# Final layernorm, residual add and output store regrouped per batch and overlapped with the last expert pair

A Trainium2 kernel in raw Bass, reviewed for correctness before it was run.

## The reference

~~~python
import numpy as np
import jax
import jax.numpy as jnp
def _softmax(x, axis=-1):
    return jax.nn.softmax(x, axis=axis)
def _gelu(x):
    return jax.nn.gelu(x, approximate=True)
def _silu(x):
    return jax.nn.silu(x)
def _sigmoid(x):
    return jax.nn.sigmoid(x)
def _layernorm(x, axis=-1, eps=1e-05):
    m = jnp.mean(x, axis=axis, keepdims=True)
    v = jnp.var(x, axis=axis, keepdims=True)
    return (x - m) / jnp.sqrt(v + eps)
def _scatter_add(tgt, idx, src, axis=0):
    return tgt.at[idx].add(src)
def _segment_sum(src, seg, n):
    return jax.ops.segment_sum(src, seg, n)
kernel_name = 'mk_sandwich_d1_jaxref_r8_905c07'
def setup_inputs(seed: int=0):
    np.random.seed(seed)
    _w = jnp.asarray
    def _L0_attn_setup():
        import jax, jax.numpy as jnp
        import numpy as np
        import math
        EMBED_DIM = 256
        N_HEADS = 16
        HEAD_DIM = EMBED_DIM // N_HEADS
        THETA_BASE = 10000.0
        def _rope_freqs(seq_len):
            i = jnp.arange(HEAD_DIM // 2, dtype=jnp.float32)
            inv_freq = 1.0 / THETA_BASE ** (2.0 * i / HEAD_DIM)
            pos = jnp.arange(seq_len, dtype=jnp.float32)
            th = jnp.outer(pos, inv_freq)
            return (jnp.cos(th), jnp.sin(th))
        def _rope(t, cos, sin):
            b, h, s, d = t.shape
            tr = t.reshape(b, h, s, d // 2, 2)
            x0, x1 = (tr[..., 0], tr[..., 1])
            r0 = x0 * cos - x1 * sin
            r1 = x0 * sin + x1 * cos
            return jnp.stack([r0, r1], axis=-1).reshape(b, h, s, d)
        key = jax.random.key(seed)
        k1, k2, k3 = jax.random.split(key, 3)
        B, S = (2, 256)
        x = jax.random.normal(k1, (B, S, EMBED_DIM), jnp.float32)
        scale = EMBED_DIM ** (-0.5)
        Wqkv = jax.random.normal(k2, (EMBED_DIM, 3 * EMBED_DIM), jnp.float32) * scale
        Wo = jax.random.normal(k3, (EMBED_DIM, EMBED_DIM), jnp.float32) * scale
        return {'x': x, 'Wqkv': Wqkv, 'Wo': Wo}
    _L0_attn_in = _L0_attn_setup()
    def _L0_ffn_setup():
        import jax, jax.numpy as jnp
        import numpy as np
        E = 32
        K = 8
        H = 256
        F = 96
        B, S = (1, 128)
        def _moe(x, wg, w1, v1, w2):
            T = x.shape[0]
            logits = x @ wg.T
            scores = jax.nn.softmax(logits, axis=-1)
            weights, idx = jax.lax.top_k(scores, K)
            weights = weights / jnp.sum(weights, axis=-1, keepdims=True)
            flat_e = idx.reshape(-1)
            flat_t = jnp.repeat(jnp.arange(T), K)
            flat_w = weights.reshape(-1)
            order = jnp.argsort(flat_e)
            e_s = flat_e[order]
            t_s = flat_t[order]
            w_s = flat_w[order]
            group_sizes = jnp.bincount(e_s, length=E).astype(jnp.int32)
            xs = x[t_s]
            g = jax.lax.ragged_dot(xs, w1, group_sizes)
            u = jax.lax.ragged_dot(xs, v1, group_sizes)
            h = jax.nn.silu(g) * u
            ys = jax.lax.ragged_dot(h, w2, group_sizes)
            out = jnp.zeros((T, x.shape[1]), x.dtype).at[t_s].add(ys * w_s[:, None])
            return out
        key = jax.random.key(seed)
        k0, k1, k2, k3, k4 = jax.random.split(key, 5)
        scale = 0.02
        return {'hidden_states': jax.random.normal(k0, (B, S, H), jnp.float32), 'wg': jax.random.normal(k1, (E, H), jnp.float32) * scale, 'w1': jax.random.normal(k2, (E, H, F), jnp.float32) * scale, 'v1': jax.random.normal(k3, (E, H, F), jnp.float32) * scale, 'w2': jax.random.normal(k4, (E, F, H), jnp.float32) * scale}
    _L0_ffn_in = _L0_ffn_setup()
    _d = {'L0_attn_x': _L0_attn_in['x'], 'L0_attn_Wqkv': _L0_attn_in['Wqkv'], 'L0_attn_Wo': _L0_attn_in['Wo'], 'L0_ffn_wg': _L0_ffn_in['wg'], 'L0_ffn_w1': _L0_ffn_in['w1'], 'L0_ffn_v1': _L0_ffn_in['v1'], 'L0_ffn_w2': _L0_ffn_in['w2']}
    _x0 = _d['L0_attn_x']
    _d['L0_attn_x'] = jax.random.normal(jax.random.fold_in(jax.random.key(seed), 1), (4, 512, 256), dtype=_x0.dtype)
    del _x0
    return _d
def reference(L0_attn_x, L0_attn_Wqkv, L0_attn_Wo, L0_ffn_wg, L0_ffn_w1, L0_ffn_v1, L0_ffn_w2):
    def _L0_attn_ref(x, Wqkv, Wo):
        import jax, jax.numpy as jnp
        import numpy as np
        import math
        EMBED_DIM = 256
        N_HEADS = 16
        HEAD_DIM = EMBED_DIM // N_HEADS
        THETA_BASE = 10000.0
        def _rope_freqs(seq_len):
            i = jnp.arange(HEAD_DIM // 2, dtype=jnp.float32)
            inv_freq = 1.0 / THETA_BASE ** (2.0 * i / HEAD_DIM)
            pos = jnp.arange(seq_len, dtype=jnp.float32)
            th = jnp.outer(pos, inv_freq)
            return (jnp.cos(th), jnp.sin(th))
        def _rope(t, cos, sin):
            b, h, s, d = t.shape
            tr = t.reshape(b, h, s, d // 2, 2)
            x0, x1 = (tr[..., 0], tr[..., 1])
            r0 = x0 * cos - x1 * sin
            r1 = x0 * sin + x1 * cos
            return jnp.stack([r0, r1], axis=-1).reshape(b, h, s, d)
        B, S, E = x.shape
        H, D = (N_HEADS, E // N_HEADS)
        qkv = x @ Wqkv
        q, k, v = jnp.split(qkv, 3, axis=-1)
        heads = lambda t: t.reshape(B, S, H, D).transpose(0, 2, 1, 3)
        q, k, v = (heads(q), heads(k), heads(v))
        cos, sin = _rope_freqs(S)
        q = _rope(q, cos, sin)
        k = _rope(k, cos, sin)
        scores = jnp.einsum('bhqd,bhkd->bhqk', q, k) / math.sqrt(D)
        causal = jnp.tril(jnp.ones((S, S), dtype=bool))
        scores = jnp.where(causal, scores, -jnp.inf)
        attn = jax.nn.softmax(scores, axis=-1)
        op = jnp.einsum('bhqk,bhkd->bhqd', attn, v)
        op = op.transpose(0, 2, 1, 3).reshape(B, S, E)
        return op @ Wo
    def _L0_ffn_ref(hidden_states, wg, w1, v1, w2):
        import jax, jax.numpy as jnp
        import numpy as np
        E = 32
        K = 8
        H = 256
        F = 96
        B, S = (1, 128)
        def _moe(x, wg, w1, v1, w2):
            T = x.shape[0]
            logits = x @ wg.T
            scores = jax.nn.softmax(logits, axis=-1)
            weights, idx = jax.lax.top_k(scores, K)
            weights = weights / jnp.sum(weights, axis=-1, keepdims=True)
            flat_e = idx.reshape(-1)
            flat_t = jnp.repeat(jnp.arange(T), K)
            flat_w = weights.reshape(-1)
            order = jnp.argsort(flat_e)
            e_s = flat_e[order]
            t_s = flat_t[order]
            w_s = flat_w[order]
            group_sizes = jnp.bincount(e_s, length=E).astype(jnp.int32)
            xs = x[t_s]
            g = jax.lax.ragged_dot(xs, w1, group_sizes)
            u = jax.lax.ragged_dot(xs, v1, group_sizes)
            h = jax.nn.silu(g) * u
            ys = jax.lax.ragged_dot(h, w2, group_sizes)
            out = jnp.zeros((T, x.shape[1]), x.dtype).at[t_s].add(ys * w_s[:, None])
            return out
        Bb, Ss, Hh = hidden_states.shape
        x = hidden_states.reshape(Bb * Ss, Hh)
        out = _moe(x, wg, w1, v1, w2)
        return out.reshape(Bb, Ss, Hh)
    x = L0_attn_x
    x = x + _layernorm(_L0_attn_ref(_layernorm(x, axis=-1), L0_attn_Wqkv, L0_attn_Wo), axis=-1)
    x = x + _layernorm(_L0_ffn_ref(_layernorm(x, axis=-1), L0_ffn_wg, L0_ffn_w1, L0_ffn_v1, L0_ffn_w2), axis=-1)
    return x
_drawn_inputs = setup_inputs
def setup_inputs(seed=0):
    import zlib
    import numpy as np
    out = dict(_drawn_inputs(seed))
    spreads = {}
    factors = {}
    for name, (base, spread) in spreads.items():
        noise = np.random.default_rng([zlib.crc32(name.encode()), seed]).standard_normal(out[name].shape)
        drawn = base * np.exp(spread * noise) if base else spread * noise
        out[name] = jnp.asarray(drawn.astype(out[name].dtype))
    for name, factor in factors.items():
        out[name] = (out[name] * factor).astype(out[name].dtype)
    return out
~~~

## The kernel before

This version passed the check below.

Parts that the change does not touch are left out, as marked.

~~~python
import concourse.bass as bass
from concourse import mybir
from contextlib import ExitStack
F32 = mybir.dt.float32
F32R = mybir.dt.float32r
BF16 = mybir.dt.bfloat16
ACTF = mybir.ActivationFunctionType
ALU = mybir.AluOpType
AXX = mybir.AxisListType.X
P = 128
BATCHES, SEQ, EMB = 4, 512, 256
TOKENS = BATCHES * SEQ
TILES = TOKENS // P
QT = SEQ // P
KC = EMB // P
HEADS, HD = 16, 16
HALF = HEADS // 2
LOADS = 16 * 9
ROWS = 4 * HD + 2
VW = HD + 1
EXPERTS, TOPK, FF = 32, 8, 96
CHUNKS = TOKENS // 512
EPS = 1e-5
PAIR_BANKS = [[(0, 3, 0)], [(0, 2, 0), (0, 0, 384)], [(0, 1, 0), (1, 1, 256)], [(1, 3, 0)], [(1, 2, 0), (1, 0, 384)]]
NPAIR = HALF // 2
NC = len(PAIR_BANKS) * NPAIR
KPLACE = {(h, 3 - r): (w, col) for w, bank in enumerate(PAIR_BANKS) for h, r, col in bank}
RING = 2 * len(PAIR_BANKS)
CLOSE_AT = {1: 0, 2: 0, 3: 1, 4: 1, 5: 2, 6: 3, 7: 4, 8: 5, 9: 5, 10: 6, 11: 7, 12: 7, 13: 8}
PROJECT_AT = {0: 0, 1: 0, 2: 1, 3: 1, 4: 2, 5: 3, 6: 3, 7: 4}
# ... lines 31 to 41 left out
def build(nc, x, wqkv, wo, wgT, w13, w2, ident, mask, rope, out):
    ctx = ExitStack()
    with ctx:
        def sb(name, shape, dt=F32):
            return ctx.enter_context(nc.sbuf_tensor(name, shape, dt))
        def sem(name):
            return ctx.enter_context(nc.semaphore(name))
        def f32(ap):
            return ap.bitcast(F32)
        qk_dram = nc.dram_tensor("qk_dram", (2, P, 4, SEQ), F32).ap()
        max_dram = nc.dram_tensor("max_dram", (2, QT, 2, HALF, P), F32).ap()
        xt = sb("xt", [P, TILES, EMB])
        x2T = sb("x2T", [P, KC, TOKENS])
        gates = sb("gates", [P, TILES, EXPERTS])
        half = sb("half", [P, QT])
        ph1 = ExitStack()
        ph1.__enter__()
        def sb1(name, shape, dt=F32):
            return ph1.enter_context(nc.sbuf_tensor(name, shape, dt))
# ... lines 61 to 110 left out
        xl = sb("xl", [P, KC, TOKENS], F32R)
        acc = sb("acc", [P, TILES, EMB])
        w13f = sb("w13f", [P, 2, KC, 2 * FF])
        w2f = sb("w2f", [FF, 2, EMB])
# ... lines 115 to 121 left out
        hidl = sb("hidl", [FF, 4, 512], F32R)
        fin_stat = sb("fin_stat", [P, TILES, 6])
        fin_mv = sb("fin_mv", [P, TILES, 2])
        fin_var = sb("fin_var", [P, TILES])
        fin_rstd = sb("fin_rstd", [P, TILES])
        ybuf = sb("ybuf", [P, TILES, EMB])
        bank = [ctx.enter_context(nc.psum_tensor(f"bank{n}", [P, 512], F32)) for n in range(8)]
        SCORE, WEIGH, OB, QK, XT, VB = (0, 1), (2, 3), 4, 5, 6, 7
# ... lines 130 to 191 left out
        down_psum = sem("down_psum")
        acc_done = sem("acc_done")
        fin_bn = sem("fin_bn"); fin_mean = sem("fin_mean"); fin_eps = sem("fin_eps")
        fin_scale = sem("fin_scale"); fin_norm = sem("fin_norm"); fin_ready = sem("fin_ready")
        s_out = sem("s_out")
        s_spare = sem("s_spare")
        block = ctx.enter_context(nc.Block())
        UNITS = 2 * CHUNKS
        EPAIRS = EXPERTS // 2
        def alone(engine):
            engine.sem_inc(s_spare, 1)
        @block.sync
        def _(sp):
            sp.dma_start(xt[:, 0:QT, :], x[0].rearrange("(t p) e -> p t e", p=P)).then_inc(s_x, 16)
            sp.dma_start(wqkv_sb[:], wqkv.rearrange("(c p) n -> p c n", p=P)).then_inc(s_const, 16)
            sp.dma_start(ident_f[:], ident).then_inc(s_const, 16)
# ... lines 208 to 210 left out
            sp.dma_start(wg_sb[:], wgT.rearrange("(c p) n -> p c n", p=P)).then_inc(s_const, 16)
            for b in range(1, BATCHES):
                sp.wait_ge(s_x, 16 * b)
                sp.dma_start(xt[:, b * QT:(b + 1) * QT, :],
                             x[b].rearrange("(t p) e -> p t e", p=P)).then_inc(s_x, 16)
            sp.wait_ge(s_ones, 7)
            def spill(b):
                for i in range(QT):
                    t = QT * b + i
                    for c, part, ready in ((0, qkTh, qkTh_ready), (1, qkTl, qkTl_ready)):
                        sp.wait_ge(ready, t + 1)
                        alone(sp)
                        sp.dma_start(qk_dram[c, :, :, i * P:(i + 1) * P], f32(part[:])).then_inc(s_spill, 16)
                    sp.wait_ge(s_spill, 32 * t + 32)
                    alone(sp)
            def load_stacks(b, f):
                u = 2 * b + f
                wait(sp, weigh_psum, (u - 2) * NC + NC)
                alone(sp)
                sp.dma_start(f32(qs[f][4 * HD:ROWS]), zeros.unsqueeze(1).broadcast_to([2, HALF, SEQ])
                             ).then_inc(s_load, 16)
                for stack, w, cuts in ((qs[f], f, (0, 1, 0, 1)), (ks[f], 2 + f, (0, 0, 1, 1))):
                    for r, c in enumerate(cuts):
                        sp.dma_start(f32(stack[r * HD:(r + 1) * HD]),
                                     qk_dram[c, :, w, :].rearrange("(a d) t -> d a t", d=HD)).then_inc(s_load, 16)
                sp.wait_ge(s_load, LOADS * u + LOADS)
                alone(sp)
            def load_maxima(b, f):
                u = 2 * b + f
                sp.wait_ge(maxT_ready, u + 1)
                alone(sp)
                sp.dma_start(max_dram[f].rearrange("i c a t -> (i c a) t"), maxT[f * P // 2:(f + 1) * P // 2]).then_inc(s_max_out, 16)
                sp.wait_ge(s_max_out, 16 * u + 16)
                alone(sp)
                sp.dma_start(f32(qs[f][4 * HD:ROWS]).rearrange("c a (i t) -> c a i t", i=QT),
                             max_dram[f].rearrange("i c a t -> c a i t")).then_inc(s_max_in, 16)
                sp.wait_ge(s_max_in, 16 * u + 16)
                alone(sp)
            spill(0)
            load_stacks(0, 0)
            load_maxima(0, 0)
            load_stacks(0, 1)
            load_maxima(0, 1)
            with sp.Fori(0, BATCHES - 1) as b:
                spill(b + 1)
                for f in range(2):
                    load_stacks(b + 1, f)
                    load_maxima(b + 1, f)
            sp.wait_ge(gates_ready, TILES)
            def load_expert(e, slot):
                sp.dma_start(w13f[:, slot], w13[bass.ds(e, 1)].rearrange("o (c p) n -> p (o c) n", p=P)
                             ).then_inc(w_load[slot], 16)
                sp.dma_start(w2f[:, slot], w2[bass.ds(e, 1)].rearrange("o f n -> f (o n)")
                             ).then_inc(w_load[slot], 16)
            load_expert(0, 0)
            load_expert(1, 1)
            with sp.Fori(0, EPAIRS - 1) as ep:
                for slot in range(2):
                    sp.wait_ge(w_split, 2 * ep + slot + 1)
                    load_expert(2 * ep + 2 + slot, slot)
            for t in range(TILES):
                sp.wait_ge(fin_ready, t + 1)
                sp.dma_start(out[t // QT, (t % QT) * P:(t % QT + 1) * P, :], ybuf[:, t, :]).then_inc(s_out, 16)
            sp.wait_ge(s_out, 16 * TILES)
        @block.gpsimd
        def _(pool):
            for k, (buffer, value) in enumerate((
                    (maxhl[:], 0.0), (oT[:], 0.0), (f32(ks[0][4 * HD:ROWS]), 1.0), (f32(ks[1][4 * HD:ROWS]), 1.0),
                    (vs[:], 0.0), (vs[:, 0, :, :, 0::2, HD], 1.0), (vs[:, 1, :, :, 0::2, HD], 1.0))):
                if k:
                    pool.wait_ge(s_ones, k)
                nc.gpsimd.memset(buffer, value).then_inc(s_ones, 1)
            pool.wait_ge(s_prep, 1)
            def project(b, i, step):
                t = b * QT + i
                if step == 5:
                    pool.wait_ge(rope_parts, t + 1)
                    nc.gpsimd.tensor_tensor(rope_cos[:], rope_cos[:], rope_sin[:], ALU.add).then_inc(rope_done, 1)
            def close(b, i, step):
                T, r = b * QT + i, i % 2
                if step == 5:
                    pool.wait_ge(post_eps, T + 1)
                    nc.gpsimd.tensor_tensor(post_rstd[:, r:r + 1], post_var[:, r:r + 1], half[:, 0:1], ALU.pow
                                            ).then_inc(post_scale, 1)
                    pool.wait_ge(y_norm, T + 1)
                    tile = xt[:, bass.ds(T, 1), :].rearrange("p o e -> p (o e)")
                    nc.gpsimd.tensor_tensor(tile, tile, y_sb[:, r], ALU.add).then_inc(x1_ready, 1)
                if step == 7:
                    pool.wait_ge(post2_eps, T + 1)
                    nc.gpsimd.tensor_tensor(post_rstd[:, r:r + 1], post_var[:, r:r + 1], half[:, 0:1], ALU.pow
                                            ).then_inc(post2_scale, 1)
            def project_batch_norm(b):
                pool.wait_ge(ln1_eps, b + 1)
                nc.gpsimd.tensor_tensor(ln1_rstd[:], ln1_var[:], half[:], ALU.pow).then_inc(ln1_scale, 1)
            def slot(b, f, side_project, side_close, before):
                for pos in range(NC):
                    if pos == 0 and side_project is not None:
                        project_batch_norm(side_project)
                    if side_project is not None:
                        for i, s in project_steps(pos):
                            project(side_project, i, s)
                    if side_close is not None:
                        for i, s in close_steps(pos):
                            close(side_close, i, s)
            project_batch_norm(0)
            for i in range(QT):
                project(0, i, 5)
            slot(0, 0, None, None, None)
            with pool.Fori(0, BATCHES - 1) as b:
                slot(b, 1, b + 1, None, (b, 0, NPAIR - 1))
                slot(b + 1, 0, None, b, (b, 1, NPAIR - 1))
            slot(BATCHES - 1, 1, None, None, (BATCHES - 1, 0, NPAIR - 1))
            for pos in range(NC):
                for i, s in close_steps(pos):
                    close(BATCHES - 1, i, s)
            pool.wait_ge(gates_ready, TILES)
            def weights(ep, slot):
                e = 2 * ep + slot
                pool.wait_ge(w_load[slot], 32 * ep + 32)
                alone(pool)
                nc.gpsimd.tensor_copy(w13h[:, slot], w13f[:, slot]).then_inc(wh_made, 1)
                nc.gpsimd.tensor_copy(w2h[:, slot], w2f[:, slot]).then_inc(wh_made, 1)
                pool.wait_ge(wh_made, 2 * e + 2)
                nc.gpsimd.tensor_tensor(w13l[:, slot], w13f[:, slot], f32(w13h[:, slot]), ALU.subtract)
                nc.gpsimd.tensor_tensor(w2l[:, slot], w2f[:, slot], f32(w2h[:, slot]), ALU.subtract
                                        ).then_inc(w_split, 1)
            def hidden_low(ep, n):
                u = UNITS * ep + n
                pool.wait_ge(hidh_ready, u + 1)
                nc.gpsimd.tensor_tensor(hidl[:, n % 4], hid[:, n % 2], f32(hidh[:, n % 4]), ALU.subtract
                                        ).then_inc(hidl_ready, 1)
            weights(0, 0)
            weights(0, 1)
            hidden_low(0, 0)
            hidden_low(0, 1)
            with pool.Fori(0, EPAIRS - 1) as ep:
                for n in range(2, UNITS + 2):
                    hidden_low(ep + n // UNITS, n % UNITS)
                    if n == 5:
                        pool.wait_ge(down_psum, UNITS * ep + CHUNKS)
                        weights(ep + 1, 0)
                pool.wait_ge(down_psum, UNITS * ep + UNITS)
                weights(ep + 1, 1)
            for n in range(2, UNITS):
                hidden_low(EPAIRS - 1, n)
            for t in range(TILES):
                pool.wait_ge(fin_eps, t + 1)
                nc.gpsimd.tensor_tensor(fin_rstd[:, t:t + 1], fin_var[:, t:t + 1], half[:, 0:1], ALU.pow
                                        ).then_inc(fin_scale, 1)
                pool.wait_ge(fin_norm, t + 1)
                nc.gpsimd.tensor_tensor(ybuf[:, t, :], ybuf[:, t, :], xt[:, t, :], ALU.add
                                        ).then_inc(fin_ready, 1)
        @block.scalar
        def _(act):
            act.sem_inc(exp_done, 2)
            def project(b, i, step):
                t = b * QT + i
                if step == 2:
                    act.wait_ge(xnT_psum, t + 1)
                    wait(act, qkv_psum, t)
                    nc.scalar.copy(xnT[:], bank[XT][:, 0:EMB].rearrange("p (c n) -> p c n", c=KC)
                                   ).then_inc(xnT_ready, 1)
                if step == 4:
                    act.wait_ge(qkv_psum, t + 1)
                    if i == 0:
                        wait(act, v_ready, 4 * b)
                    nc.scalar.copy(v_stage[:, i], bank[VB][:, 0:EMB].rearrange("p (h d) -> p h d", h=HEADS)
                                   ).then_inc(v_staged, 1)
                if step == 7:
                    act.wait_ge(qkT_psum, t + 1)
                    wait(act, s_spill, 32 * t)
                    nc.scalar.copy(qkTh[:], bank[SCORE[i % 2]][:, :].rearrange("p (w n) -> p w n", w=4)
                                   ).then_inc(qkTh_ready, 1)
            def place_v(b, f):
                act.wait_ge(v_staged, QT * b + QT)
                if not isinstance(b, int):
                    act.wait_ge(pv_psum, 2 * (2 * b + f - 1) * NPAIR + 4)
                for h in range(2):
                    nc.scalar.copy(vs[:, f, :, :, 2 * h, 0:HD], v_stage[:, :, f * HALF + h:(f + 1) * HALF:2]
                                   ).then_inc(v_ready, 1)
            def maxima_out(b, f):
                u = 2 * b + f
                act.wait_ge(maxT_psum, u + 1)
                wait(act, s_max_out, 16 * u)
                rows = slice(f * P // 2, (f + 1) * P // 2)
                nc.scalar.copy(maxT[rows], bank[SCORE[0]][rows, 0:P]).then_inc(maxT_ready, 1)
            def close(b, i, step):
                T, r = b * QT + i, i % 2
                if step == 2:
                    act.wait_ge(attnT_psum, T + 2)
                    nc.scalar.copy(attnT[:, r], bank[QK][:, 0:EMB].rearrange("p (c n) -> p c n", c=KC)
                                   ).then_inc(attnT_ready, 1)
                if step == 9:
                    act.wait_ge(xn2T_psum, T + 1)
                    xn2T = bank[XT][:, 0:EMB].rearrange("p (c n) -> p c n", c=KC)
                    nc.scalar.copy(x2T_tile[:, r], xn2T)
                    nc.scalar.copy(x2T[:, :, bass.ds(T * P, P)], xn2T).then_inc(x2T_ready, 1)
                if step == 11:
                    act.wait_ge(router_psum, T + 1)
                    nc.scalar.copy(logits[:, r], bank[XT][:, EMB:EMB + EXPERTS]).then_inc(logits_ready, 1)
                if step == 13:
                    act.wait_ge(negtop_ready, T + 1)
                    nc.scalar.activation(expl[:, r], logits[:, r], ACTF.Exp, bias=negtop[:, r:r + 1]
                                         ).then_inc(expl_ready, 1)
            def exponentials(b, f, c):
                u = 2 * b + f
# ... lines 417 to 451 left out
            slot(0, 0, None, None, None)
            with act.Fori(0, BATCHES - 1) as b:
                slot(b, 1, b + 1, None, (b, 0, NPAIR - 1))
                slot(b + 1, 0, None, b, (b, 1, NPAIR - 1))
            slot(BATCHES - 1, 1, None, None, (BATCHES - 1, 0, NPAIR - 1))
            copy_transposed(BATCHES - 1, 1, NPAIR - 1)
            for pos in range(NC):
                for i, s in close_steps(pos):
                    close(BATCHES - 1, i, s)
            act.wait_ge(gates_ready, TILES)
            for c in range(KC):
                nc.scalar.copy(xh[:, c], x2T[:, c]).then_inc(xh_cut, 1)
            def unit(ep, n):
                u = UNITS * ep + n
                act.wait_ge(gu_psum, u + 1)
                nc.scalar.activation(silu[:, n % 2], bank[n % 2][0:FF, :], ACTF.Silu).then_inc(silu_ready, 1)
                act.wait_ge(hid_ready, u + 1)
                nc.scalar.copy(hidh[:, n % 4], hid[:, n % 2]).then_inc(hidh_ready, 1)
            with act.Fori(0, EPAIRS) as ep:
                for n in range(UNITS):
                    unit(ep, n)
        @block.vector
        def _(dve):
            dve.sem_inc(max_done, 2)
            nc.vector.memset(half[:], -0.5).then_inc(s_prep, 1)
            dve.wait_ge(s_const, 16 * 6)
            nc.vector.tensor_copy(ident_b[:], ident_f[:]).then_inc(s_prep, 1)
            nc.vector.tensor_copy(mask_b[:], mask_f).then_inc(s_prep, 1)
            def tile_of(buf, T):
                return buf[:, bass.ds(T, 1), :].rearrange("p o e -> p (o e)")
            def mean_var(n, stat, mv, var, src, s_bn, s_mean, s_eps):
                alone(dve)
                nc.vector.bn_stats(stat, src).then_inc(s_bn, 1)
                dve.wait_ge(s_bn, n + 1)
                alone(dve)
                nc.vector.bn_aggr(mv, stat).then_inc(s_mean, 1)
                dve.wait_ge(s_mean, n + 1)
                nc.vector.tensor_scalar(var, mv[:, 1:2], EPS, None, ALU.add).then_inc(s_eps, 1)
            def batch_norm_stats(b):
                dve.wait_ge(s_x, 16 * b + 16)
                alone(dve)
                for i in range(QT):
                    nc.vector.bn_stats(ln1_stat[:, i], tile_of(xt, b * QT + i)).then_inc(ln1_bn, 1)
                dve.wait_ge(ln1_bn, QT * b + QT)
                alone(dve)
                for i in range(QT):
                    nc.vector.bn_aggr(ln1_mv[:, i], ln1_stat[:, i]).then_inc(ln1_mean, 1)
                dve.wait_ge(ln1_mean, QT * b + QT)
                nc.vector.tensor_scalar(ln1_var[:], ln1_mv[:, :, 1], EPS, None, ALU.add).then_inc(ln1_eps, 1)
            def project(b, i, step):
                t = b * QT + i
                if step == 0:
                    if i == 0:
                        dve.wait_ge(ln1_scale, b + 1)
                    wait(dve, xnT_psum, t)
                    nc.vector.tensor_scalar(xn[:], tile_of(xt, t), ln1_mv[:, i, 0:1], ln1_rstd[:, i:i + 1],
                                            ALU.subtract, ALU.mult).then_inc(xn_ready, 1)
                if step == 4:
                    dve.wait_ge(qkv_psum, t + 1)
# ... lines 511 to 513 left out
                    sin = rope_sb[:, i, 1].unsqueeze(2)
                    nc.vector.tensor_tensor(rope_cos[:], qk, cos.broadcast_to([P, 2, HEADS, HD]), ALU.mult)
                    for o in range(2):
                        last = nc.vector.tensor_tensor(rope_sin[:, :, :, o::2], qk[:, :, :, 1 - o::2],
                                                       sin[:, :, :, o::2].broadcast_to([P, 2, HEADS, HD // 2]), ALU.mult)
                    last.then_inc(rope_parts, 1)
                if step == 7:
                    dve.wait_ge(qkTh_ready, t + 1)
                    wait(dve, s_spill, 32 * t)
                    nc.vector.tensor_tensor(qkTl[:], bank[SCORE[i % 2]][:, :].rearrange("p (w n) -> p w n", w=4),
                                            f32(qkTh[:]), ALU.subtract).then_inc(qkTl_ready, 1)
            def row_maxima(b, f, c):
                u = 2 * b + f
# ... lines 527 to 531 left out
                S = bank[SCORE[c % 2]]
# ... lines 533 to 541 left out
            def cut_maxima(b, f):
# ... lines 543 to 546 left out
                dve.wait_ge(maxh_ready, u + 1)
                nc.vector.tensor_tensor(maxhl[:, f, :, 1, :], negmax[:], maxhl[:, f, :, 0, :], ALU.subtract
                                        ).then_inc(maxl_ready, 1)
            def normalise(b, f, p):
                n = (2 * b + f) * NPAIR + p
                dve.wait_ge(o_psum, n + 1)
                O = bank[OB][:, :].rearrange("p (i n) -> p i n", i=QT)[:, :, 0:2 * VW].rearrange("p i (a v) -> p a i v", a=2)
# ... lines 554 to 557 left out
                nc.vector.tensor_tensor(goal.rearrange("p i a d -> p a i d"), O[:, :, :, 0:HD],
                                        o_inv[:].unsqueeze(3).broadcast_to([P, 2, QT, HD]), ALU.mult
                                        ).then_inc(attn_ready, 1)
            def join_halves(b):
# ... lines 562 to 564 left out
            def close(b, i, step):
                T, r = b * QT + i, i % 2
                if step == 4:
                    dve.wait_ge(wo_psum, T + 1)
                    mean_var(T, post_stat[:, r], post_mv[:, r], post_var[:, r:r + 1], bank[VB][:, 0:EMB],
                             post_bn, post_mean, post_eps)
                if step == 5:
                    dve.wait_ge(post_scale, T + 1)
                    nc.vector.tensor_scalar(y_sb[:, r], bank[VB][:, 0:EMB], post_mv[:, r, 0:1], post_rstd[:, r:r + 1],
                                            ALU.subtract, ALU.mult).then_inc(y_norm, 1)
                if step == 6:
                    dve.wait_ge(x1_ready, T + 1)
                    mean_var(T, post_stat[:, r], post_mv[:, r], post_var[:, r:r + 1], tile_of(xt, T),
                             post2_bn, post2_mean, post2_eps)
                if step == 7:
                    dve.wait_ge(post2_scale, T + 1)
                    nc.vector.tensor_scalar(xn2[:, r], tile_of(xt, T), post_mv[:, r, 0:1], post_rstd[:, r:r + 1],
                                            ALU.subtract, ALU.mult).then_inc(xn2_ready, 1)
                if step == 12:
                    dve.wait_ge(logits_ready, T + 1)
                    alone(dve)
                    nc.vector.max(top[:, r], logits[:, r]).then_inc(top_ready, 1)
                    dve.wait_ge(top_ready, T + 1)
                    nc.vector.tensor_scalar(negtop[:, r:r + 1], top[:, r, 0:1], -1.0, None, ALU.mult
                                            ).then_inc(negtop_ready, 1)
                    nc.vector.match_replace(struck[:, r], top[:, r], logits[:, r], -3.0e38).then_inc(struck_ready, 1)
# ... lines 591 to 593 left out
                if step == 13:
                    dve.wait_ge(expl_ready, T + 1)
                    dve.wait_ge(chosen_ready, T + 1)
                    nc.vector.tensor_tensor(picked[:, r], expl[:, r], chosen[:, r], ALU.mult).then_inc(picked_ready, 1)
                    dve.wait_ge(picked_ready, T + 1)
                    nc.vector.reduce_sum(gsum[:, r:r + 1], picked[:, r], AXX).then_inc(gsum_ready, 1)
                    dve.wait_ge(gsum_ready, T + 1)
                    nc.vector.reciprocal(ginv[:, r:r + 1], gsum[:, r:r + 1]).then_inc(ginv_ready, 1)
                    dve.wait_ge(ginv_ready, T + 1)
                    nc.vector.tensor_scalar(tile_of(gates, T), picked[:, r], ginv[:, r:r + 1], None, ALU.mult
                                            ).then_inc(gates_ready, 1)
            def slot(b, f, side_project, side_close, before):
# ... lines 606 to 616 left out
                            project(side_project, i, s)
                        for c in late_scores(pos):
                            row_maxima(side_project, 0, c)
                        if pos == 17:
                            cut_maxima(side_project, 0)
                    elif f == 0:
                        for c in early_scores(pos):
                            row_maxima(b, 1, c)
                        if pos == 15:
                            cut_maxima(b, 1)
                    if side_close is not None:
                        for i, s in close_steps(pos):
                            close(side_close, i, s)
            batch_norm_stats(0)
            for pos in range(NC):
                for i, s in project_steps(pos):
                    project(0, i, s)
            for c in range(NC):
                row_maxima(0, 0, c)
            cut_maxima(0, 0)
            slot(0, 0, None, None, None)
            with dve.Fori(0, BATCHES - 1) as b:
                slot(b, 1, b + 1, None, (b, 0, NPAIR - 1))
                slot(b + 1, 0, None, b, (b, 1, NPAIR - 1))
            slot(BATCHES - 1, 1, None, None, (BATCHES - 1, 0, NPAIR - 1))
            normalise(BATCHES - 1, 1, NPAIR - 1)
            for pos in range(NC):
                for i, s in close_steps(pos):
                    close(BATCHES - 1, i, s)
            dve.wait_ge(gates_ready, TILES)
            for c in range(KC):
                dve.wait_ge(xh_cut, c + 1)
                nc.vector.tensor_tensor(xl[:, c], x2T[:, c], f32(xh[:, c]), ALU.subtract).then_inc(xl_cut, 1)
            for c in range(2):
                nc.vector.memset(acc[:, c * TILES // 2:(c + 1) * TILES // 2], 0.0).then_inc(acc_done, 1)
            def hidden(ep, n, first=False):
                u = UNITS * ep + n
                dve.wait_ge(silu_ready, u + 1)
                if not first:
                    dve.wait_ge(hidl_ready, u - 1)
                nc.vector.tensor_tensor(hid[:, n % 2], silu[:, n % 2], bank[2 + n % 2][0:FF, :], ALU.mult
                                        ).then_inc(hid_ready, 1)
            def gather_up(ep, n):
                u = UNITS * ep + n
                e = 2 * ep + n // CHUNKS
                c = n % CHUNKS
                dve.wait_ge(down_psum, u + 1)
                dve.wait_ge(acc_done, u + 2)
                for k in range(4):
                    t = 4 * c + k
                    r = nc.vector.scalar_tensor_tensor(
                        acc[:, t, :], bank[4 + 2 * (n % 2) + k // 2][:, (k % 2) * EMB:(k % 2 + 1) * EMB],
                        gates[:, t, bass.ds(e, 1)], acc[:, t, :], ALU.mult, ALU.add)
                r.then_inc(acc_done, 1)
            hidden(0, 0, first=True)
            hidden(0, 1, first=True)
            with dve.Fori(0, EPAIRS - 1) as ep:
                for n in range(2, UNITS + 2):
                    hidden(ep + n // UNITS, n % UNITS)
                    gather_up(ep, n - 2)
            ep = EPAIRS - 1
            for n in range(2, UNITS + 2):
                if n < UNITS:
                    hidden(ep, n)
                gather_up(ep, n - 2)
            for t in range(TILES):
                dve.wait_ge(acc_done, UNITS * EPAIRS + 2)
                mean_var(t, fin_stat[:, t], fin_mv[:, t], fin_var[:, t:t + 1], acc[:, t, :], fin_bn, fin_mean, fin_eps)
            for t in range(TILES):
                dve.wait_ge(fin_scale, t + 1)
                nc.vector.tensor_scalar(ybuf[:, t, :], acc[:, t, :], fin_mv[:, t, 0:1], fin_rstd[:, t:t + 1],
                                        ALU.subtract, ALU.mult).then_inc(fin_norm, 1)
        @block.tensor
        def _(pe):
            pe.sem_inc(pv_psum, 4)
            pe.sem_inc(attnT_psum, 1)
            pe.wait_ge(s_const, 16 * 6)
            pe.wait_ge(s_prep, 3)
            pe.wait_ge(s_ones, 7)
            def transpose2(dst, src):
                for c in range(KC):
                    last = nc.tensor.matmul(dst[:, c * P:(c + 1) * P], src[:, c * P:(c + 1) * P], ident_f[:],
                                            is_transpose=True, start=True, stop=True)
                return last
            def product(dst, a, w):
                for c in range(KC):
                    last = nc.tensor.matmul(dst, a[:, c], w[:, c], start=(c == 0), stop=(c == KC - 1))
                return last
            def project(b, i, step):
                t = b * QT + i
                if step == 1:
                    pe.wait_ge(xn_ready, t + 1)
                    wait(pe, xnT_ready, t)
                    transpose2(bank[XT], xn).then_inc(xnT_psum, 1)
                if step == 3:
                    pe.wait_ge(xnT_ready, t + 1)
                    wait(pe, rope_parts, t)
                    wait(pe, v_staged, t)
                    product(bank[QK][:, :], xnT, wqkv_sb[:, :, 0:2 * EMB])
                    product(bank[VB][:, 0:EMB], xnT, wqkv_sb[:, :, 2 * EMB:]).then_inc(qkv_psum, 1)
                if step == 6:
                    pe.wait_ge(rope_done, t + 1)
                    wait(pe, qkTl_ready, t)
                    for w in range(4):
                        last = nc.tensor.matmul(
                            bank[SCORE[i % 2]][:, w * P:(w + 1) * P],
                            rope_cos[:, w // 2, (w % 2) * HALF:(w % 2 + 1) * HALF].rearrange("p h d -> p (h d)"),
                            ident_f[:], is_transpose=True, start=True, stop=True)
                    last.then_inc(qkT_psum, 1)
            def add_masks(S, cols, a, w):
                first, last = cols[0] // P, cols[-1] // P
                blocks = S[:, :].rearrange("p (a n) -> p a n", n=P)[:, first:last + 1:max(last - first, 1)]
                nc.tensor.matmul(blocks, a[:], w[:].unsqueeze(1).broadcast_to([P, len(cols), P]),
                                 start=True, stop=False, skip_group_check=True)
            def scores(b, f, c):
                u = 2 * b + f
                if c == 0:
                    pe.wait_ge(s_load, LOADS * u + LOADS)
                    wait(pe, maxT_ready, u)
                pe.wait_ge(max_done, u * NC + c + 1)
                S = bank[SCORE[c % 2]]
                add_masks(S, [col + P * i for h, i, col in PAIR_BANKS[c % 5]], ident_b, mask_b)
                for h, i, col in PAIR_BANKS[c % 5]:
                    a = 2 * (c // 5) + h
                    L = P * (i + 1)
                    last = nc.tensor.matmul(S[:, col:col + L], qs[f][:, a, i * P:(i + 1) * P], ks[f][:, a, 0:L],
# ... lines 743 to 751 left out
            def weigh(b, f, c):
# ... lines 753 to 756 left out
                S = bank[WEIGH[c % 2]]
# ... lines 758 to 843 left out
            slot(0, 0, None, None, None)
            with pe.Fori(0, BATCHES - 1) as b:
                slot(b, 1, b + 1, None, (b, 0, NPAIR - 1))
                slot(b + 1, 0, None, b, (b, 1, NPAIR - 1))
            slot(BATCHES - 1, 1, None, None, (BATCHES - 1, 0, NPAIR - 1))
            weigh_values(BATCHES - 1, 1, NPAIR - 1, 1)
            transpose_output(BATCHES - 1, 1, NPAIR - 1)
            for pos in range(NC):
                for i, s in close_steps(pos):
                    close(BATCHES - 1, i, s)
            def gate_up(ep, n, first=False):
                u = UNITS * ep + n
                slot, c = n // CHUNKS, n % CHUNKS
                if c == 0:
                    pe.wait_ge(w_split, 2 * ep + slot + 1)
# ... lines 859 to 868 left out
            def down(ep, n):
                u = UNITS * ep + n
                slot = n // CHUNKS
                pe.wait_ge(hidh_ready, u + 1)
                pe.wait_ge(hidl_ready, u + 1)
                pe.wait_ge(acc_done, u + 1)
                for k in range(4):
                    dst = bank[4 + 2 * (n % 2) + k // 2][:, (k % 2) * EMB:(k % 2 + 1) * EMB]
# ... lines 877 to 879 left out
                r.then_inc(down_psum, 1)
            pe.wait_ge(gates_ready, TILES)
            pe.wait_ge(xl_cut, KC)
            gate_up(0, 0, first=True)
            gate_up(0, 1, first=True)
            with pe.Fori(0, EPAIRS - 1) as ep:
                for n in range(2, UNITS + 2):
                    gate_up(ep + n // UNITS, n % UNITS)
                    down(ep, n - 2)
            ep = EPAIRS - 1
            for n in range(2, UNITS + 2):
                if n < UNITS:
                    gate_up(ep, n)
                down(ep, n - 2)
_INS = ['L0_attn_x', 'L0_attn_Wqkv', 'L0_attn_Wo', 'L0_ffn_wg', 'L0_ffn_w1', 'L0_ffn_v1', 'L0_ffn_w2']
def kernel(**inputs):
# ... lines 896 to 916 left out
    args = [nc.dram_tensor(n, a.shape, mb.dt.from_np(a.dtype), kind="ExternalInput").ap() for n, a in arrays.items()]
    args.append(nc.dram_tensor("out", (BATCHES, SEQ, EMB), mb.dt.float32, kind="ExternalOutput").ap())
# ... lines 919 to 922 left out
~~~

## The change

The closing layernorm over the MoE accumulator used to start only after the last expert had been accumulated for all sixteen tiles. It now works on groups of four tiles: as soon as the last expert's contribution to a chunk is in `acc`, VectorE takes that chunk's statistics, GpSimd computes four reciprocal deviations in one `pow`, and VectorE normalises one step later. The residual add stays per tile, while the output leaves in DMAs of two tiles each. The aim is to hide most of the tail behind the remaining matmul units and to issue fewer small instructions and DMAs.

~~~diff
--- before.py
+++ after.py
@@ -267,12 +267,13 @@
             with sp.Fori(0, EPAIRS - 1) as ep:
                 for slot in range(2):
                     sp.wait_ge(w_split, 2 * ep + slot + 1)
                     load_expert(2 * ep + 2 + slot, slot)
-            for t in range(TILES):
-                sp.wait_ge(fin_ready, t + 1)
-                sp.dma_start(out[t // QT, (t % QT) * P:(t % QT + 1) * P, :], ybuf[:, t, :]).then_inc(s_out, 16)
-            sp.wait_ge(s_out, 16 * TILES)
+            for t in range(0, TILES, 2):
+                sp.wait_ge(fin_ready, t + 2)
+                sp.dma_start(out[t // QT, (t % QT) * P:(t % QT + 2) * P, :].rearrange("(t p) e -> p t e", p=P),
+                             ybuf[:, t:t + 2, :]).then_inc(s_out, 16)
+            sp.wait_ge(s_out, 8 * TILES)
         @block.gpsimd
         def _(pool):
             for k, (buffer, value) in enumerate((
                     (maxhl[:], 0.0), (oT[:], 0.0), (f32(ks[0][4 * HD:ROWS]), 1.0), (f32(ks[1][4 * HD:ROWS]), 1.0),
@@ -352,15 +353,16 @@
                 pool.wait_ge(down_psum, UNITS * ep + UNITS)
                 weights(ep + 1, 1)
             for n in range(2, UNITS):
                 hidden_low(EPAIRS - 1, n)
-            for t in range(TILES):
-                pool.wait_ge(fin_eps, t + 1)
-                nc.gpsimd.tensor_tensor(fin_rstd[:, t:t + 1], fin_var[:, t:t + 1], half[:, 0:1], ALU.pow
-                                        ).then_inc(fin_scale, 1)
-                pool.wait_ge(fin_norm, t + 1)
-                nc.gpsimd.tensor_tensor(ybuf[:, t, :], ybuf[:, t, :], xt[:, t, :], ALU.add
-                                        ).then_inc(fin_ready, 1)
+            for b in range(BATCHES):
+                ts = slice(b * QT, b * QT + QT)
+                pool.wait_ge(fin_eps, b + 1)
+                nc.gpsimd.tensor_tensor(fin_rstd[:, ts], fin_var[:, ts], half[:], ALU.pow).then_inc(fin_scale, 1)
+                for t in range(b * QT, b * QT + QT):
+                    pool.wait_ge(fin_norm, t + 1)
+                    nc.gpsimd.tensor_tensor(ybuf[:, t, :], ybuf[:, t, :], xt[:, t, :], ALU.add
+                                            ).then_inc(fin_ready, 1)
         @block.scalar
         def _(act):
             act.sem_inc(exp_done, 2)
             def project(b, i, step):
@@ -667,8 +669,26 @@
                     r = nc.vector.scalar_tensor_tensor(
                         acc[:, t, :], bank[4 + 2 * (n % 2) + k // 2][:, (k % 2) * EMB:(k % 2 + 1) * EMB],
                         gates[:, t, bass.ds(e, 1)], acc[:, t, :], ALU.mult, ALU.add)
                 r.then_inc(acc_done, 1)
+            def final_stats(b):
+                ts = range(b * QT, b * QT + QT)
+                dve.wait_ge(acc_done, UNITS * (EPAIRS - 1) + CHUNKS + b + 3)
+                alone(dve)
+                for t in ts:
+                    nc.vector.bn_stats(fin_stat[:, t], acc[:, t, :]).then_inc(fin_bn, 1)
+                dve.wait_ge(fin_bn, QT * b + QT)
+                alone(dve)
+                for t in ts:
+                    nc.vector.bn_aggr(fin_mv[:, t], fin_stat[:, t]).then_inc(fin_mean, 1)
+                dve.wait_ge(fin_mean, QT * b + QT)
+                nc.vector.tensor_scalar(fin_var[:, ts[0]:ts[0] + QT], fin_mv[:, ts[0]:ts[0] + QT, 1], EPS, None, ALU.add
+                                        ).then_inc(fin_eps, 1)
+            def final_norm(b):
+                dve.wait_ge(fin_scale, b + 1)
+                for t in range(b * QT, b * QT + QT):
+                    nc.vector.tensor_scalar(ybuf[:, t, :], acc[:, t, :], fin_mv[:, t, 0:1], fin_rstd[:, t:t + 1],
+                                            ALU.subtract, ALU.mult).then_inc(fin_norm, 1)
             hidden(0, 0, first=True)
             hidden(0, 1, first=True)
             with dve.Fori(0, EPAIRS - 1) as ep:
                 for n in range(2, UNITS + 2):
@@ -678,15 +698,13 @@
             for n in range(2, UNITS + 2):
                 if n < UNITS:
                     hidden(ep, n)
                 gather_up(ep, n - 2)
-            for t in range(TILES):
-                dve.wait_ge(acc_done, UNITS * EPAIRS + 2)
-                mean_var(t, fin_stat[:, t], fin_mv[:, t], fin_var[:, t:t + 1], acc[:, t, :], fin_bn, fin_mean, fin_eps)
-            for t in range(TILES):
-                dve.wait_ge(fin_scale, t + 1)
-                nc.vector.tensor_scalar(ybuf[:, t, :], acc[:, t, :], fin_mv[:, t, 0:1], fin_rstd[:, t:t + 1],
-                                        ALU.subtract, ALU.mult).then_inc(fin_norm, 1)
+                if n - 2 >= CHUNKS:
+                    final_stats(n - 2 - CHUNKS)
+                if n - 3 >= CHUNKS:
+                    final_norm(n - 3 - CHUNKS)
+            final_norm(BATCHES - 1)
         @block.tensor
         def _(pe):
             pe.sem_inc(pv_psum, 4)
             pe.sem_inc(attnT_psum, 1)
~~~

## The check

The check is the build for the chip, then a run in the instruction-level simulator with its race detector on. The run must end, and the outputs must be finite and agree with the reference within bounds. The ways it can end:

A. it passes
B. a data race: two accesses to the same memory (SBUF, PSUM or DRAM) that nothing orders, a PSUM bank conflict among them
C. a semaphore race: a wait that different increments can meet, or an increment or clear that is not ordered with a wait and can change what the wait sees
D. deadlock or hang: instructions wait on each other for ever, whether the build finds the cycle, the simulator stops, or the run times out
E. NaN or inf turns up in an output or on the way
F. wrong values: finite, but they differ from the reference by more than the check allows
G. a read of memory that was never written or still holds another tile's data, or an access out of bounds
H. the build refuses the kernel: no space, an operand or instruction that the hardware rules do not allow, or a check of the builder such as low-precision accumulation
I. the chip stops the program with an error

## The review, before the run

The constants that matter are TILES = 16, QT = 4, CHUNKS = 4, UNITS = 8, EPAIRS = 16 and BATCHES = 4.

**Is `acc` final when its statistics are read?** This is the place that deserves the least trust. The two memsets bring `acc_done` to 2, and each `gather_up` adds one, so unit u leaves it at u + 3. In the last pair, `final_stats(n - 2 - CHUNKS)` follows `gather_up(ep, n - 2)`. That unit is 120 + 4 + b, which leaves 127 + b. The wait `UNITS * (EPAIRS - 1) + CHUNKS + b + 3` is also 127 + b. The unit has c = b and writes tiles 4b to 4b+3, which are exactly the tiles in `ts`. Since n - 2 >= CHUNKS selects slot 1, this is expert 31, and nothing writes these tiles afterwards. Later `gather_up` calls write other tiles. Only the last of the four accumulating instructions increments, as before; the engine is in order.

**Call schedule.** n runs from 2 to 9. Statistics run at n = 6, 7, 8, 9 for b = 0 to 3. Norms run at n = 7, 8, 9 for b = 0 to 2, and `final_norm(BATCHES - 1)` covers b = 3. Each batch gets one call of each.

**Deadlock.** `final_norm(0)` at n = 7 now makes VectorE wait for GpSimd before the last units are gathered.
- GpSimd must first leave `hidden_low(15, 7)`, which needs `hidh_ready` 128 and therefore `hid_ready` 128. VectorE issues `hidden(ep, 7)` earlier in the same trip, so that wait can be met.
- GpSimd then needs `fin_eps` 1, given at n = 6.
- For b = 1 it needs `fin_norm` 4 from `final_norm(0)` and `fin_eps` 2 from `final_stats(1)`. The latter precedes `final_norm(0)`, and the next batches repeat this order.
- TensorE's `down(15, 7)` needs `acc_done` 128, which `gather_up(ep, 5)` gives before `final_norm(0)`. Units 6 and 7 have their `hidl_ready` before GpSimd enters the tail. No cycle is left.

**Counts.**
- `fin_bn` and `fin_mean` rise by four per batch against waits of 4b + 4.
- `fin_eps` and `fin_scale` rise by one per batch against b + 1.
- `fin_norm` and `fin_ready` stay per tile and reach 16. The last store waits for 14 + 2 = 16.
- Eight stores of 16 give 128, which equals `8 * TILES`.
- Each of these has one producing queue, so no wait can be met by a foreign increment.

**Same-engine hazards on VectorE.** `bn_stats` to `bn_aggr` is guarded by `fin_bn`, and `bn_aggr` to the epsilon add by `fin_mean`. The latter also covers `final_norm`'s reads of `fin_mv`. The sequence, with its `alone(dve)` calls, copies `batch_norm_stats`, which already passes.

**Cross-engine buffers.** `fin_var` goes to GpSimd under `fin_eps`, and `fin_rstd` comes back under `fin_scale`. GpSimd writes the next group only after waiting for all four `fin_norm` counts. `ybuf` is written by VectorE, updated by GpSimd after `fin_norm` t + 1, and read by the DMA after `fin_ready` t + 2. Every tile has its own slot, so nothing is reused in flight. If phase-one storage lies beneath these buffers, its accesses are ordered long before through the expert units' semaphores.

**Shapes.** `half` is [P, QT] and matches the four-column `pow`, as in `project_batch_norm`. `fin_mv[:, ts[0]:ts[0] + QT, 1]` is [P, 4], like `ln1_mv[:, :, 1]`. The store takes rows 0:256 or 256:512 of a batch as `p t e`, matching `ybuf[:, t:t + 2, :]`, and never crosses a batch. Its rearrangement is the one used to load `x`.

**PSUM, space, numerics.** The tail touches no PSUM, all buffers keep their size, and the arithmetic per element is unchanged. Every column read has been written.

Chances: A 94%, B 2%, C 1%, D 1%, E 0.3%, F 0.7%, G 0.3%, H 0.5%, I 0.2%.

Forecast: A.

## The result

The version passed the check.

## Which parts matter

Each of these was run through the same check:

- the change without its part at lines 271 to 274 (from `for t in range(TILES):`) of the kernel before: passed the check
- the change without its part at lines 356 to 362 (from `for t in range(TILES):`) of the kernel before: read memory that it had not written, or went out of bounds ("RuntimeError: Attempt to read data for sbuf tensor fin_rstd (id: 73) accessed memory that's potentially conflicting with /   - ks1 (line 60, ")

## Why

The final section is a hand-over between VectorE, GpSimd and the store queue, and each of its counts changed or was kept deliberately.

**`acc` must be final.** `acc_done` starts at 2 from the memsets and gains one per `gather_up`. Unit u therefore leaves it at u + 3. `final_stats(b)` follows `gather_up` of unit 120 + 4 + b, and its wait `UNITS * (EPAIRS - 1) + CHUNKS + b + 3` comes to 127 + b, exactly that unit's value. The unit is expert 31 with c = b, the last writer of tiles 4b to 4b + 3. A constant one smaller would be met by the unit before, leaving the last accumulate into these tiles unguarded against `bn_stats` (not run).

**One grain on both sides of `fin_eps` and `fin_scale`.** VectorE now raises `fin_eps` once per batch. GpSimd answers with one `pow` over four columns, and its single `fin_scale` increment stands for all four. `final_norm(b)` waits for `fin_scale` b + 1 and then reads four columns of `fin_rstd`.

The run without the GpSimd part decides this place. There GpSimd keeps its per-tile loop: after `fin_eps` 1 it fills one column and raises `fin_scale` to 1. That satisfies `dve.wait_ge(fin_scale, b + 1)` for batch 0, and the next column `final_norm(0)` reads has not been written. The check stopped with "Attempt to read data for sbuf tensor fin_rstd", naming `ks1`, so those bytes had last belonged to a phase-one tensor. By the counts the mix could not have finished anyway: the old loop waits for `fin_eps` up to 16, and only 4 increments exist. The read came first.

**The one-step delay of `final_norm`.** In the last loop the first `final_norm(0)` stands at n = 7, behind `hidden(ep, 7)` of the same trip. GpSimd reaches its tail only after `hidden_low(15, 7)`, which waits for `hidh_ready` 128. ScalarE gives that count after `hid_ready` 128, and `hidden(ep, 7)` gives `hid_ready` 128.

Had `final_norm(0)` been issued at n = 6, directly after `final_stats(0)`, VectorE would wait for `fin_scale` 1 with `hidden(ep, 7)` still behind it in its own queue. GpSimd would wait in `hidden_low(15, 7)` for that instruction, with the `pow` behind it. Neither could move (not run). As written, `if n - 3 >= CHUNKS` avoids this.

**Later batches.** GpSimd needs `fin_norm` for all four tiles of batch b and then `fin_eps` b + 2. VectorE issues `final_stats(b + 1)` before `final_norm(b)`, so both arrive.

**Stores.** `fin_ready` is still raised once per tile. Each paired store waits for t + 2, and eight stores of 16 give 128, equal to `8 * TILES`. The run without this part passed: sixteen single stores against the same `fin_ready` also work. The store change is independent of the rest and is not needed for correctness.

**VectorE reading its own results.** The Trainium skill's VectorE page says that program order on the engine does not make a read after a write safe. The waits on `fin_bn` and `fin_mean` order the statistics, and `fin_scale` orders the reciprocal deviations.

No run leaves out the VectorE part alone, and no run shows the time saved.

## On a chip

The pass does not show that the tail is shorter on a chip, nor how GpSimd's `pow` rounds there; nothing shown settles either. For the hazard that the Trainium skill's VectorE page measured on trn2, a fresh [P, 1] statistic read stale as the next operation's scalar operand, the code has waits between the `bn_aggr`, `pow` and normalise instructions.

## The review in hindsight

The review was right, and two steps decided it. It matched 120 + 4 + b + 3 with the constant in `final_stats`, and it checked that VectorE issues `hidden(ep, 7)` before `final_norm(0)` while GpSimd is still in `hidden_low(15, 7)`. The second is the finer point: one trip earlier, the same call would have closed a cycle. The review gives the facts but does not say that the delay by one step is what removes the cycle.

It listed the per-batch counts of `fin_eps` and `fin_scale` correctly but ranked `acc` as the place of least trust. The run without the GpSimd part shows how much rests on those counts: one increment that stands for one column instead of four leads to an unwritten read. The review left open whether phase-one storage lies beneath the final buffers ("If phase-one storage lies beneath these buffers"). The tool message names `ks1` under `fin_rstd`, so it does there; the allocation lines in between are partly left out.

## What to carry to other kernels

When a semaphore changes from one increment per tile to one per group, change producer and consumer together and ask how many elements one increment now vouches for. A consumer that reads four columns on an increment backed by one passes its wait and can read memory not yet written, as the run without the GpSimd part did. When a semaphore keeps its grain and its consumer alone is regrouped, as with `fin_ready` here, check among other things that the threshold is the last member's count, that the final total is recomputed, and that the producer does not wait for the consumer between members of one group.
